# A change to a kernel

A Trainium2 kernel in Tile. Each change is traced through the code before it is run; then its result is given, and at the end why.

## The inputs

From the reference program:

~~~python
kernel_name = 'mk_adj_resnorm_d4_adj_64_a9a1d7'
~~~

The reference program's inputs, by name, type and shape:

~~~text
x: float32 [8, 2048, 64]
adj: float32 [2048, 2048]
L0_gnn_embedding: float32 [2048, 16]
L0_gnn_weight: float32 [16, 3, 64, 64]
L0_gnn_bias: float32 [16, 64]
L1_gnn_net_params: float32 [8192]
L2_gnn_weight_self: float32 [64, 64]
L2_gnn_weight_neighbor: float32 [64, 64]
L2_gnn_bias: float32 [64]
L3_gnn_weight: float32 [320, 64]
L3_gnn_bias: float32 [64]
~~~

## The kernel

This version passes the check below.

~~~python
from contextlib import ExitStack
import concourse.bass as bass
import concourse.tile as tile
from concourse import mybir
from concourse.bass import ts
from concourse.masks import make_identity
from concourse._compat import with_exitstack
F32 = mybir.dt.float32
AF = mybir.ActivationFunctionType
ALU = mybir.AluOpType
AX = mybir.AxisListType
PSUM = bass.MemoryType.PSUM
DRAM = bass.MemoryType.DRAM
P = 128
EPS = 1e-5
GW = 512
TG = GW // P
A11, A12, A22, S1, S2, S3, S4 = range(7)
DONE = (0, 3, 2, 1)
class Pump:
    def __init__(self):
        self.jobs = []
        self.rate = 1
        self.gate = None
        self.owed = 0
    def add(self, gen):
        self.jobs.append(gen)
    def mark(self):
        self.gate = self.jobs[-1] if self.jobs else None
    def pass_mark(self):
        while self.gate in self.jobs:
            self.step(1)
    def step(self, n=1):
        self.owed += n
        n, self.owed = int(self.owed), self.owed - int(self.owed)
        while n > 0 and self.jobs:
            try:
                next(self.jobs[0])
                n -= 1
            except StopIteration:
                self.jobs.pop(0)
    def drain(self):
        while self.jobs:
            self.step(1)
@with_exitstack
def kernel_body(
    ctx: ExitStack,
    tc: tile.TileContext,
    x: bass.AP,
    xT: bass.AP,
    blocks: bass.AP,
    emb: bass.AP,
    embT: bass.AP,
    w_l0: bass.AP,
    b_l0: bass.AP,
    w_l1: bass.AP,
    w_self: bass.AP,
    w_neigh: bass.AP,
    b_l2: bass.AP,
    w_l3: bass.AP,
    b_l3: bass.AP,
    out: bass.AP,
):
    nc = tc.nc
    N, BF = x.shape
    D = emb.shape[2]
    F = b_l0.shape[1]
    B = BF // F
    NT = N // P
    NG = N // GW
    NP = B // 2
    DH = D // 2
    RING = 4
    BLK = TG * GW
    big = ctx.enter_context(tc.tile_pool(name="big", bufs=1))
    const = ctx.enter_context(tc.tile_pool(name="const", bufs=1))
    small = ctx.enter_context(tc.tile_pool(name="small", bufs=1))
    ring = ctx.enter_context(tc.tile_pool(name="ring", bufs=RING))
    ring2 = None
    sums = ctx.enter_context(tc.tile_pool(name="sums", bufs=1))
    dram = ctx.enter_context(tc.tile_pool(name="dram", bufs=1, space=DRAM))
    t1T = dram.tile([NP, P, N], F32, tag="t1T", name="t1T")
    pump = Pump()
    first = ExitStack()
    xy = big.tile([P, NT, 2, BF], F32, tag="xy", name="xy")
    x_v = x.rearrange("(t p) c -> p t c", p=P)
    out_v = out.rearrange("(t p) c -> p t c", p=P)
    comb = [dram.tile([8, P, BLK], F32, tag=f"comb{q}", name=f"comb{q}") for q in range(7)]
    def slice_chunk(ns, j, parts=1):
        a = ring.tile([P, NG, TG * P], F32, tag="a", name="a")
        src = blocks[:, j, :, ns].rearrange("i p m n -> p i (m n)")
        for c in range(parts):
            cols = ts(c, TG * P // parts)
            nc.sync.dma_start(a[:, :, cols], src[:, :, cols])
        return a
    chunks = {}
    for j in range(NG):
        chunks[0, j] = slice_chunk(0, j, 1 if j else 2)
        for k in range(1 if j else TG):
            tq = slice(j * TG, (j + 1) * TG) if j else slice(k, k + 1)
            nc.scalar.dma_start(xy[:, tq, 0, :], x_v[:, tq, :])
    ident = const.tile([P, P], F32, tag="ident", name="ident")
    make_identity(nc, ident)
    W1A, W1B, W2N, W2S, W3X, W3A, W3AA = range(7)
    wd = const.tile([P, 7, P], F32, tag="wd", name="wd")
    b2 = const.tile([P, F], F32, tag="b2", name="b2")
    b3 = const.tile([P, F], F32, tag="b3", name="b3")
    def xcol(slot, t, p):
        return xy[:, t, slot, ts(p, 2 * F)]
    loads = 0
    banks = 0
    p_mm2 = None
    def load(q, s):
        nonlocal loads
        loads += 1
        pool = ring2 if ring2 is not None and loads > RING and loads % (RING + 3) > RING else ring
        a = pool.tile([P, TG, TG, P], F32, tag="a", name="a")
        if q in (A11, A12, A22) and s < 4:
            i, j = {A11: (0, 0), A12: (0, 2), A22: (2, 2)}[q]
            nc.sync.dma_start(a, blocks[i + s // 2, j + s % 2])
        else:
            nc.sync.dma_start(a, comb[q][s].rearrange("p (n m c) -> p n m c", n=TG, m=TG))
        return a
    def product(src, feature, between=None, rate=1, own=None):
        def quarter(h, c):
            return xy[:, h * NT // 2 : (h + 1) * NT // 2, src, c * 4 * F : (c + 1) * 4 * F]
        def add(out, a, b, op=ALU.add):
            nc.vector.tensor_tensor(out, a, b, op)
            return out
        def new_t():
            return sums.tile([P, NT // 2, 4 * F], F32, tag="T", name="T", bufs=3)
        def new_c():
            return sums.tile([P, 4, GW], F32, tag="C", name="C", bufs=4)
        def inner(q, b, finish):
            b11, b12, b21, b22 = (
                b[:, hm * TG : (hm + 1) * TG, ts(hc, 2 * F)] for hm in range(2) for hc in range(2)
            )
            def new():
                return sums.tile([P, TG, 2 * F], F32, tag="t", name="t", bufs=5)
            t1 = add(new(), b12, b11, ALU.subtract)
            t2 = add(new(), b22, t1, ALU.subtract)
            t3 = add(new(), b22, b12, ALU.subtract)
            t4 = add(new(), b21, t2, ALU.subtract)
            def mul(ps, s, xb, start, stop=True):
                a = load(q, s)
                for m in range(TG):
                    nc.tensor.matmul(
                        ps, xb[:, m, :], a[:, :, m, :], start=(start and m == 0),
                        stop=(m == TG - 1), skip_group_check=True,
                    )
                pump.step(pump.rate)
            def bank(n):
                nonlocal banks
                banks += 1
                pool = p_mm if p_mm2 is None or banks % 3 else p_mm2
                return pool.tile([P, GW], F32, tag="mm", name=f"mm{n}")
            pa, pb = bank("a"), bank("b")
            mul(pa, 0, b11, True)
            p1 = sums.tile([P, GW], F32, tag="p1", name="p1")
            nc.scalar.copy(p1, pa)
            mul(pb, 5, t2, True)
            u2 = add(sums.tile([P, GW], F32, tag="u2", name="u2"), pb, p1)
            mul(pa, 1, b21, False)
            finish(0, pa, None, None)
            mul(pb, 6, t3, False)
            u3 = add(sums.tile([P, GW], F32, tag="u3", name="u3"), pb, p1)
            pc = bank("c")
            mul(pc, 4, t1, True)
            finish(3, pc, u3, u3)
            mul(pb, 3, t4, False)
            finish(2, pb, p1, u3)
            mul(pc, 7, b22, False)
            finish(1, pc, u2, u2)
        def fresh(c):
            def finish(blk, ps, plus, tmp):
                if plus is None:
                    nc.scalar.copy(c[:, blk, :], ps)
                else:
                    add(c[:, blk, :], ps, plus)
            return finish
        def onto(c, base, give=None):
            def finish(blk, ps, plus, tmp):
                if plus is None:
                    add(c[:, blk, :], ps, base[:, blk, :])
                else:
                    add(tmp, ps, plus)
                    add(c[:, blk, :], tmp, base[:, blk, :])
                if give is not None:
                    hand_over(c, *give, blk)
            return finish
        def hand_over(c, ih, ch, blk):
            pump.add(feature(2 * ih + blk // 2, 2 * ch + blk % 2, c[:, blk, :]))
        def prior(ih, ch):
            if own is not None:
                for blk in DONE:
                    pump.add(own(2 * ih + blk // 2, 2 * ch + blk % 2))
        b11, b12, b21, b22 = (quarter(h, c) for h in range(2) for c in range(2))
        pump.pass_mark()
        u, v = new_c(), new_c()
        inner(A11, b11, fresh(u))
        t1 = add(new_t(), b12, b11, ALU.subtract)
        inner(S1, t1, fresh(v))
        pump.drain()
        pump.rate = rate
        if between is not None:
            between()
        t2 = add(new_t(), b22, t1, ALU.subtract)
        prior(0, 0)
        c = new_c()
        inner(A12, b21, onto(c, u, (0, 0)))
        t3 = add(new_t(), b22, b12, ALU.subtract)
        t4 = add(new_t(), b21, t2, ALU.subtract)
        prior(0, 1)
        prior(1, 0)
        inner(S2, t2, onto(u, u))
        c = new_c()
        add(c, u, v)
        inner(S4, b22, onto(c, c, (0, 1)))
        pump.mark()
        prior(1, 1)
        inner(S3, t3, onto(u, u))
        add(v, v, u)
        for blk in DONE:
            hand_over(v, 1, 1, blk)
        inner(A22, t4, onto(u, u, (1, 0)))
    def to_nodes(dst, pool, tiles, p, hT):
        pt = pool.tile([P, TG, P], F32, tag="pt", name="pt_n")
        for k in range(TG):
            nc.tensor.transpose(pt[:, k, :], hT[:, ts(k, P)], ident)
        nc.scalar.copy(xy[:, tiles, dst, ts(p, 2 * F)], pt)
    def layernorm(i, p0, n, slot, mean=False, store=False):
        cols = slice(p0 * 2 * F, (p0 + n) * 2 * F)
        tiles = slice(i * TG, (i + 1) * TG)
        shape = [P, TG, 2 * n, F]
        v = xy[:, tiles, slot, cols].rearrange("p t (b f) -> p t b f", f=F)
        def new(tag, shape=shape[:3], bufs=1):
            return small.tile(shape, F32, tag=f"{tag}{n}", name=tag, bufs=bufs)
        if mean:
            sm = new("sm")
            nc.vector.tensor_reduce(sm, v, AX.X, ALU.add)
            nc.vector.scalar_tensor_tensor(
                v, sm.unsqueeze(3).to_broadcast(shape), -1.0 / F, v, ALU.mult, ALU.add
            )
        sq = small.tile([P, TG, 4, F], F32, tag="sq", name="sq")[:, :, : 2 * n, :]
        nc.scalar.activation(sq, v, AF.Square)
        yield
        ss = new("ss")
        nc.vector.tensor_reduce(ss, sq, AX.X, ALU.add)
        nc.vector.tensor_scalar(ss, ss, 1.0 / F, EPS, ALU.mult, ALU.add)
        rs = new("rs")
        nc.vector.reciprocal(rs, ss)
        nc.scalar.activation(rs, rs, AF.Sqrt)
        nw = new("nw")
        nc.vector.tensor_tensor(nw, rs, rs, ALU.mult)
        nc.vector.scalar_tensor_tensor(nw, nw, -0.5, ss, ALU.mult, ALU.mult)
        nc.vector.scalar_tensor_tensor(rs, nw, 1.5, rs, ALU.add, ALU.mult)
        nc.vector.tensor_tensor(v, v, rs.unsqueeze(3).to_broadcast(shape), ALU.mult)
        if store:
            nc.sync.dma_start(out_v[:, tiles, cols], xy[:, tiles, slot, cols])
        yield
    def then(feature, slot, single=(), **kw):
        seen = set()
        def both(i, p, hT):
            yield from feature(i, p, hT)
            seen.add((i, p))
            if (i // 2, p // 2) in single:
                yield from layernorm(i, p, 1, slot, **kw)
            elif (i, p ^ 1) in seen:
                yield from layernorm(i, p - p % 2, 2, slot, **kw)
        return both
    if True:
        l0 = first.enter_context(tc.tile_pool(name="l0", bufs=1))
        e_sb = l0.tile([P, NT, D], F32, tag="e_sb", name="e_sb")
        nc.gpsimd.dma_start(e_sb, emb)
        wn = l0.tile([P, 3, D, F], F32, tag="wn", name="wn")
        def center(w, half=slice(0, P)):
            shape = list(w.shape)
            m = small.tile([P, shape[1]], F32, tag="wm", name="wm")[half]
            nc.vector.tensor_reduce(m, w, AX.X, ALU.add)
            nc.vector.scalar_tensor_tensor(
                w, m.unsqueeze(2).to_broadcast(shape), -1.0 / F, w, ALU.mult, ALU.add
            )
        def load_weights():
            for k in range(2):
                nc.sync.dma_start(wn[k * F : (k + 1) * F], w_l0.rearrange("n i d o -> i n d o"))
            nc.gpsimd.memset(wd, 0.0)
            w3 = l0.tile([P, 5, F], F32, tag="tT", name="w3", bufs=2)
            for k in range(2):
                half = slice(k * F, (k + 1) * F)
                for i, src in ((W1A, w_l1[0]), (W1B, w_l1[1]), (W2N, w_neigh), (W2S, w_self)):
                    nc.sync.dma_start(wd[half, i, half], src)
                nc.sync.dma_start(w3[half], w_l3.rearrange("(k i) o -> i k o", i=F))
            nc.sync.dma_start(b2, b_l2.to_broadcast([P, F]))
            nc.sync.dma_start(b3, b_l3.to_broadcast([P, F]))
            return w3
        def sum_weights(w3):
            nc.vector.tensor_tensor(wn[:, 0], wn[:, 0], wn[:, 2], ALU.subtract)
            nc.vector.tensor_scalar(wn[:, 2], wn[:, 2], 2.0, None, ALU.mult)
            for k in range(2):
                half = slice(k * F, (k + 1) * F)
                nc.vector.tensor_tensor(wd[half, W3A, half], w3[half, 1], w3[half, 3], ALU.add)
                nc.vector.tensor_tensor(w3[half, 2], w3[half, 2], w3[half, 4], ALU.add)
                nc.vector.tensor_tensor(wd[half, W3X, half], w3[half, 0], w3[half, 2], ALU.subtract)
                nc.vector.tensor_scalar(wd[half, W3AA, half], w3[half, 2], 2.0, None, ALU.mult)
            for k in range(2):
                half = slice(k * F, (k + 1) * F)
                center(wd[half, W2N:, half], half)
            for w in (W2S, W3X):
                nc.vector.tensor_tensor(wd[:, w, :], wd[:, w, :], ident, ALU.add)
            center(wn.rearrange("p n d o -> p (n d) o"))
            center(b2.unsqueeze(1))
            center(b3.unsqueeze(1))
        def prepare(ns, ch):
            def add(out, a, b, op=ALU.add):
                nc.vector.tensor_tensor(out, a, b, op)
            def keep(q, s0, src):
                dst = comb[q][s0 : s0 + 4].rearrange("s p (n c) -> p s n c", n=TG)
                nc.gpsimd.dma_start(dst[:, :, ns], src)
            def inner(q, q00, q01, q10, q11):
                s = sums.tile([P, 4, GW], F32, tag="C", name="si", bufs=4)
                add(s[:, 0], q10, q11)
                add(s[:, 1], s[:, 0], q00, ALU.subtract)
                add(s[:, 2], q00, q10, ALU.subtract)
                add(s[:, 3], q01, s[:, 1], ALU.subtract)
                keep(q, 4, s)
            def raw(I, J):
                return [ch[2 * J + b][:, 2 * I + a] for a in range(2) for b in range(2)]
            def outer(a, b, op):
                s = sums.tile([P, 2, 2, GW], F32, tag="T", name="so", bufs=3)
                for c in range(2):
                    add(s[:, :, c], a(c), b(c), op)
                return s
            def rq(I, J):
                return lambda c: ch[2 * J + c][:, 2 * I : 2 * I + 2]
            def sq(s):
                return lambda c: s[:, :, c]
            def put(q, s):
                flat = s.rearrange("p a b c -> p (a b) c")
                keep(q, 0, flat)
                inner(q, *(flat[:, k] for k in range(4)))
            inner(A11, *raw(0, 0))
            inner(A12, *raw(0, 1))
            inner(A22, *raw(1, 1))
            s1 = outer(rq(1, 0), rq(1, 1), ALU.add)
            put(S1, s1)
            s2 = outer(sq(s1), rq(0, 0), ALU.subtract)
            put(S2, s2)
            s4 = outer(rq(0, 1), sq(s2), ALU.subtract)
            put(S4, s4)
            s3 = outer(rq(0, 0), rq(1, 0), ALU.subtract)
            put(S3, s3)
        with tc.tile_pool(name="p_n", bufs=4, space=PSUM) as p_n, tc.tile_pool(
            name="p_tn", bufs=2, space=PSUM
        ) as p_tn, tc.tile_pool(name="p_b", bufs=1, space=PSUM) as p_b:
            bias0 = sums.tile([D, F], F32, tag="p1", name="bias0")
            nc.gpsimd.dma_start(bias0, b_l0)
            pb = p_b.tile([P, NT, F], F32, tag="pb", name="pb")
            for g in range(NG):
                eT = l0.tile([D, GW], F32, tag="xT", name="eT", bufs=2)
                nc.gpsimd.dma_start(eT, embT[:, ts(g, GW)])
                for k in range(TG):
                    nc.tensor.matmul(pb[:, g * TG + k, :], eT[:, ts(k, P)], bias0, start=True, stop=True)
            for ns in range(TG):
                tiles = slice(ns, NT, TG)
                ps = [p_n.tile([P, GW], F32, tag="mm", name="ps_n") for p in range(NP)]
                ch = [chunks.pop((ns, j)) for j in range(NG)]
                prepare(ns, ch)
                if ns == 1:
                    sum_weights(w3)
                for j in range(NG):
                    steps = [(p, m) for p in range(NP) for m in range(TG)]
                    if ns == 0 and j == 0:
                        steps = [(p, m) for m in range(TG) for p in range(NP)]
                    for k, (p, m) in enumerate(steps):
                        nc.tensor.matmul(
                            ps[p],
                            xcol(0, TG * j + m, p),
                            ch[j][:, :, ts(m, P)],
                            start=(j == 0 and m == 0),
                            stop=(j == NG - 1 and m == TG - 1),
                            skip_group_check=True,
                        )
                        if k % TG == TG - 1:
                            pump.step()
                    if ns == TG - 1:
                        v = xy[:, j * TG : (j + 1) * TG, 0, :].rearrange("p t (b f) -> p t b f", f=F)
                        bias = pb[:, j * TG : (j + 1) * TG, :].unsqueeze(2).to_broadcast([P, TG, B, F])
                        nc.vector.tensor_tensor(v, v, bias, ALU.add)
                        sm = small.tile([P, TG, B], F32, tag="xm", name="xm")
                        nc.vector.tensor_reduce(sm, v, AX.X, ALU.add)
                        nc.vector.scalar_tensor_tensor(
                            v, sm.unsqueeze(3).to_broadcast([P, TG, B, F]), -1.0 / F, v, ALU.mult, ALU.add
                        )
                for p in range(NP):
                    hT = sums.tile([P, GW], F32, tag=f"u{2 + p % 2}", name="hT")
                    nc.scalar.copy(hT, ps[p])
                    nc.sync.dma_start(
                        t1T[p].rearrange("f (i n c) -> f i n c", i=NG, n=TG)[:, :, ns],
                        hT.rearrange("f (i c) -> f i c", i=NG),
                    )
                    def back(p=p, hT=hT, tiles=tiles):
                        to_nodes(1, p_tn, tiles, p, hT)
                        yield
                    pump.add(back())
                if ns + 1 < TG:
                    for j in range(NG):
                        chunks[ns + 1, j] = slice_chunk(ns + 1, j)
                if ns == 0:
                    w3 = load_weights()
            pump.drain()
        p_mm = ctx.enter_context(tc.tile_pool(name="p_mm", bufs=2, space=PSUM))
        if True:
            p_y = first.enter_context(tc.tile_pool(name="p_y", bufs=3, space=PSUM))
            order = [
                (2 * ih + k // 2, 2 * ch + k % 2)
                for ih, ch in ((0, 0), (0, 1), (1, 1), (1, 0)) for k in DONE
            ]
            fetched = {}
            def fetch(k):
                if k < len(order):
                    i, p = order[k]
                    fetched[i, p] = [l0.tile([P, GW], F32, tag=n, name=n, bufs=2) for n in ("xT", "tT")]
                    for tile_, src in zip(fetched[i, p], (xT, t1T)):
                        nc.sync.dma_start(tile_, src[p][:, ts(i, GW)])
            def feature0(g, p, hT):
                if (g, p) == order[0]:
                    fetch(0)
                fetch(order.index((g, p)) + 1)
                terms = fetched.pop((g, p)) + [hT]
                for k in range(TG):
                    t = g * TG + k
                    acc = xy[:, t, 0, ts(p, 2 * F)].rearrange("p (b f) -> p b f", f=F)
                    s = l0.tile([P, DH, 2, F], F32, tag="s", name="s", bufs=2)
                    for h in range(2):
                        y = p_y.tile([P, 2, DH * F], F32, tag="y", name="y")
                        for n in range(3):
                            for b in range(2):
                                half = slice(b * F, (b + 1) * F)
                                nc.tensor.matmul(
                                    y[:, b, :], terms[n][half, ts(k, P)],
                                    wn[half, n, h * DH : (h + 1) * DH, :],
                                    start=(n == 0), stop=(n == 2),
                                )
                        for d in range(DH):
                            e = e_sb[:, t, h * DH + d : h * DH + d + 1]
                            if h == 0:
                                nc.vector.scalar_tensor_tensor(
                                    acc, y[:, :, ts(d, F)], e, acc, ALU.mult, ALU.add
                                )
                            else:
                                nc.scalar.activation(s[:, d], y[:, :, ts(d, F)], AF.Copy, scale=e)
                        if h == 0:
                            yield
                    n = DH // 2
                    while n:
                        nc.gpsimd.tensor_tensor(s[:, :n], s[:, :n], s[:, n : 2 * n], ALU.add)
                        n //= 2
                    nc.gpsimd.tensor_tensor(acc, acc, s[:, 0], ALU.add)
                    yield
            product(1, then(feature0, 0), rate=4)
    late = p_t = p_z = None
    def to_late():
        nonlocal late, p_t, p_z, p_mm2, ring2, loads
        first.close()
        late = ctx.enter_context(tc.tile_pool(name="late", bufs=1))
        ring2 = ctx.enter_context(tc.tile_pool(name="ring2", bufs=3))
        loads = 0
        p_mm2 = ctx.enter_context(tc.tile_pool(name="p_mm2", bufs=1, space=PSUM))
        p_t = ctx.enter_context(tc.tile_pool(name="p_t2", bufs=2, space=PSUM))
        p_z = ctx.enter_context(tc.tile_pool(name="p_z", bufs=2, space=PSUM))
    def pair_transposed(g, p, slot):
        pt = p_t.tile([P, GW], F32, tag="pt", name="pt2")
        for k in range(TG):
            nc.tensor.transpose(pt[:, ts(k, P)], xy[:, g * TG + k, slot, ts(p, 2 * F)], ident)
        xT = late.tile([P, GW], F32, tag="xT", name="xT", bufs=2)
        nc.scalar.copy(xT, pt)
        return xT
    def project(terms):
        z = p_z.tile([P, TG, P], F32, tag="z", name="z")
        for k in range(TG):
            for n, (aT, w) in enumerate(terms):
                nc.tensor.matmul(
                    z[:, k, :], aT[:, ts(k, P)], wd[:, w, :],
                    start=(n == 0), stop=(n == len(terms) - 1),
                )
        return z
    def part(g, p, slot):
        return xy[:, g * TG : (g + 1) * TG, slot, ts(p, 2 * F)]
    def feature1a(g, p, hT):
        nc.scalar.activation(part(g, p, 1), project([(hT, W1A)]), AF.Relu)
        yield
    def feature1b(g, p, hT):
        z = project([(hT, W1B)])
        nc.vector.scalar_tensor_tensor(part(g, p, 0), z, 0.0, part(g, p, 0), ALU.max, ALU.add)
        yield
    product(0, feature1a, to_late)
    product(1, then(feature1b, 0, mean=True))
    def own_term(slot, w, b):
        def own(g, p):
            xT = pair_transposed(g, p, slot)
            yield
            z = project([(xT, w)])
            bias = b.unsqueeze(1).unsqueeze(1).to_broadcast([P, TG, 2, F])
            nc.vector.tensor_tensor(
                part(g, p, 1).rearrange("p t (b f) -> p t b f", f=F),
                z.rearrange("p t (b f) -> p t b f", f=F), bias, ALU.add,
            )
            yield
        return own
    def add_term(g, p, hT, w):
        nc.vector.tensor_tensor(part(g, p, 1), project([(hT, w)]), part(g, p, 1), ALU.add)
    def feature2(g, p, hT):
        add_term(g, p, hT, W2N)
        yield
    product(0, then(feature2, 1), own=own_term(0, W2S, b2), rate=1.5)
    def feature3a(g, p, hT):
        to_nodes(0, p_t, slice(g * TG, (g + 1) * TG), p, hT)
        add_term(g, p, hT, W3A)
        yield
    def feature3(g, p, hT):
        add_term(g, p, hT, W3AA)
        yield
    product(1, feature3a, own=own_term(1, W3X, b3), rate=2)
    product(0, then(feature3, 1, single=[(1, 0)], store=True), rate=2)
    pump.drain()
def kernel(
    x, adj, L0_gnn_embedding, L0_gnn_weight, L0_gnn_bias, L1_gnn_net_params,
    L2_gnn_weight_self, L2_gnn_weight_neighbor, L2_gnn_bias, L3_gnn_weight, L3_gnn_bias,
):
    import numpy as np
    import concourse.bacc as bacc
    from concourse.bass_utils import run_bass_kernel_spmd
    x = np.asarray(x)
    B, N, F = x.shape
    cut = np.asarray(adj).reshape(4, 4, 128, 4, 4, 128)
    layout = [
        ("x", x.transpose(1, 0, 2).reshape(N, B * F)),
        ("xT", x.transpose(0, 2, 1).reshape(B // 2, 2 * F, N)),
        ("blocks", cut.transpose(0, 3, 5, 1, 4, 2)),
        ("emb", np.asarray(L0_gnn_embedding).reshape(N // 128, 128, -1).transpose(1, 0, 2)),
        ("embT", np.asarray(L0_gnn_embedding).T),
        ("w_l0", np.asarray(L0_gnn_weight).transpose(1, 2, 0, 3)),
        ("b_l0", np.asarray(L0_gnn_bias)),
        ("w_l1", np.asarray(L1_gnn_net_params).reshape(2, F, F)),
        ("w_self", np.asarray(L2_gnn_weight_self)),
        ("w_neigh", np.asarray(L2_gnn_weight_neighbor)),
        ("b_l2", np.asarray(L2_gnn_bias).reshape(1, F)),
        ("w_l3", np.asarray(L3_gnn_weight)),
        ("b_l3", np.asarray(L3_gnn_bias).reshape(1, F)),
    ]
    nc = bacc.Bacc("TRN2", target_bir_lowering=False, num_devices=1)
    arrays, args = {}, []
    for name, a in layout:
        a = np.ascontiguousarray(a)
        arrays[f"in_{name}"] = a
        args.append(
            nc.dram_tensor(f"in_{name}", a.shape, mybir.dt.from_np(a.dtype), kind="ExternalInput").ap()
        )
    args.append(nc.dram_tensor("out", (N, B * F), F32, kind="ExternalOutput").ap())
    with tile.TileContext(nc) as tc:
        kernel_body(tc, *args)
    r = run_bass_kernel_spmd(nc, [arrays], core_ids=[0])
    o = np.asarray(r.results[0]["out"])
    return np.ascontiguousarray(o.reshape(N, B, F).transpose(1, 0, 2))
~~~

## The check

Each version is built for the chip and then run in the instruction-level simulator with its race detector on. The run must end, and the outputs must be finite and agree with the reference within bounds. A version can fail by a data race, a semaphore race, a deadlock, NaN or inf, wrong values, a read of memory that it has not written, or a refusal by the build. The simulator fills memory that was never written with NaN and refuses most reads of bytes that still belong to an earlier tile. Tile gives a tile its slot at its first write; tiles of one tag take their slots in the order in which the code first writes them, while other ready work may be reordered; a deadlock over slots is found when the kernel is built. The race detector takes semaphore waits and drains, with what follows from them, as order. Queue order serves between TensorE's matmuls and transposes, except in the row-tile case below; on another engine it does not order a compute instruction's write after an earlier compute instruction's read, whatever the distance. It also counts as data races, when nothing orders them, two engines on one PSUM bank and 32-partition quadrant, reads included; two matmuls from different row tiles of one tiling mode into one bank and quadrant; and two Pool instructions in which different Q7 cores both read or both write the same 16 partitions, the cores being counted from each operand's start partition. A wait on an engine's compute instruction covers its earlier compute instructions. Most reads of SBUF or PSUM bytes last written under another tensor's name are refused, padding included.

## Change 1, to the kernel above

~~~diff
--- before.py
+++ after.py
@@ -70,7 +70,7 @@
     NG = N // GW
     NP = B // 2
     DH = D // 2
-    RING = 4
+    RING = 5
     BLK = TG * GW
     big = ctx.enter_context(tc.tile_pool(name="big", bufs=1))
     const = ctx.enter_context(tc.tile_pool(name="const", bufs=1))
@@ -85,28 +85,28 @@
     xy = big.tile([P, NT, 2, BF], F32, tag="xy", name="xy")
     x_v = x.rearrange("(t p) c -> p t c", p=P)
     out_v = out.rearrange("(t p) c -> p t c", p=P)
-    comb = [dram.tile([8, P, BLK], F32, tag=f"comb{q}", name=f"comb{q}") for q in range(7)]
-    def slice_chunk(ns, j, parts=1):
-        a = ring.tile([P, NG, TG * P], F32, tag="a", name="a")
-        src = blocks[:, j, :, ns].rearrange("i p m n -> p i (m n)")
-        for c in range(parts):
-            cols = ts(c, TG * P // parts)
-            nc.sync.dma_start(a[:, :, cols], src[:, :, cols])
-        return a
-    chunks = {}
-    for j in range(NG):
-        chunks[0, j] = slice_chunk(0, j, 1 if j else 2)
-        for k in range(1 if j else TG):
-            tq = slice(j * TG, (j + 1) * TG) if j else slice(k, k + 1)
-            nc.scalar.dma_start(xy[:, tq, 0, :], x_v[:, tq, :])
+    comb = [dram.tile([7, P, BLK], F32, tag=f"comb{q}", name=f"comb{q}") for q in range(7)]
+    def slice_chunk():
+        return ring.tile([P, NG, TG * P], F32, tag="a", name="a")
+    def load_slice(a, ns, j, rows=slice(0, NG)):
+        nc.sync.dma_start(a[:, rows], blocks[rows, j, :, ns].rearrange("i p m n -> p i (m n)"))
+    HT, HB = NT // 2, BF // 2
+    chunks = {(0, j): slice_chunk() for j in range(NG)}
+    for rows in (slice(0, NG // 2), slice(NG // 2, NG)):
+        for j in range(NG):
+            load_slice(chunks[0, j], 0, j, rows)
+    for c in range(2):
+        for h in range(2):
+            n = 4 if h == c == 0 else 1
+            for k in range(n):
+                tq = slice(h * HT + k * HT // n, h * HT + (k + 1) * HT // n)
+                nc.scalar.dma_start(xy[:, tq, 0, ts(c, HB)], x_v[:, tq, ts(c, HB)])
     ident = const.tile([P, P], F32, tag="ident", name="ident")
     make_identity(nc, ident)
     W1A, W1B, W2N, W2S, W3X, W3A, W3AA = range(7)
     wd = const.tile([P, 7, P], F32, tag="wd", name="wd")
     b2 = const.tile([P, F], F32, tag="b2", name="b2")
     b3 = const.tile([P, F], F32, tag="b3", name="b3")
-    def xcol(slot, t, p):
-        return xy[:, t, slot, ts(p, 2 * F)]
     loads = 0
     banks = 0
     p_mm2 = None
@@ -128,7 +128,7 @@
             nc.vector.tensor_tensor(out, a, b, op)
             return out
         def new_t():
-            return sums.tile([P, NT // 2, 4 * F], F32, tag="T", name="T", bufs=3)
+            return sums.tile([P, NT // 2, 4 * F], F32, tag="T", name="T", bufs=2)
         def new_c():
             return sums.tile([P, 4, GW], F32, tag="C", name="C", bufs=4)
         def inner(q, b, finish):
@@ -136,19 +136,21 @@
                 b[:, hm * TG : (hm + 1) * TG, ts(hc, 2 * F)] for hm in range(2) for hc in range(2)
             )
             def new():
-                return sums.tile([P, TG, 2 * F], F32, tag="t", name="t", bufs=5)
+                return sums.tile([P, TG, 2 * F], F32, tag="t", name="t", bufs=4)
             t1 = add(new(), b12, b11, ALU.subtract)
             t2 = add(new(), b22, t1, ALU.subtract)
             t3 = add(new(), b22, b12, ALU.subtract)
             t4 = add(new(), b21, t2, ALU.subtract)
-            def mul(ps, s, xb, start, stop=True):
-                a = load(q, s)
+            def mul(ps, s, xb, start, a=None):
+                if a is None:
+                    a = load(q, s)
                 for m in range(TG):
                     nc.tensor.matmul(
                         ps, xb[:, m, :], a[:, :, m, :], start=(start and m == 0),
                         stop=(m == TG - 1), skip_group_check=True,
                     )
                 pump.step(pump.rate)
+                return a
             def bank(n):
                 nonlocal banks
                 banks += 1
@@ -158,9 +160,11 @@
             mul(pa, 0, b11, True)
             p1 = sums.tile([P, GW], F32, tag="p1", name="p1")
             nc.scalar.copy(p1, pa)
-            mul(pb, 5, t2, True)
+            s2 = mul(pb, 5, t2, True)
             u2 = add(sums.tile([P, GW], F32, tag="u2", name="u2"), pb, p1)
-            mul(pa, 1, b21, False)
+            s4 = mul(pa, 1, b21, False)
+            for m in range(TG):
+                nc.gpsimd.tensor_tensor(s4[:, :, m, :], s4[:, :, m, :], s2[:, :, m, :], ALU.subtract)
             finish(0, pa, None, None)
             mul(pb, 6, t3, False)
             u3 = add(sums.tile([P, GW], F32, tag="u3", name="u3"), pb, p1)
@@ -169,7 +173,7 @@
             finish(3, pc, u3, u3)
             mul(pb, 3, t4, False)
             finish(2, pb, p1, u3)
-            mul(pc, 7, b22, False)
+            mul(pc, 7, b22, False, s4)
             finish(1, pc, u2, u2)
         def fresh(c):
             def finish(blk, ps, plus, tmp):
@@ -209,20 +213,20 @@
         c = new_c()
         inner(A12, b21, onto(c, u, (0, 0)))
         t3 = add(new_t(), b22, b12, ALU.subtract)
-        t4 = add(new_t(), b21, t2, ALU.subtract)
         prior(0, 1)
-        prior(1, 0)
         inner(S2, t2, onto(u, u))
+        add(t2, b21, t2, ALU.subtract)
         c = new_c()
         add(c, u, v)
         inner(S4, b22, onto(c, c, (0, 1)))
         pump.mark()
         prior(1, 1)
+        prior(1, 0)
         inner(S3, t3, onto(u, u))
         add(v, v, u)
         for blk in DONE:
             hand_over(v, 1, 1, blk)
-        inner(A22, t4, onto(u, u, (1, 0)))
+        inner(A22, t2, onto(u, u, (1, 0)))
     def to_nodes(dst, pool, tiles, p, hT):
         pt = pool.tile([P, TG, P], F32, tag="pt", name="pt_n")
         for k in range(TG):
@@ -284,7 +288,7 @@
             for k in range(2):
                 nc.sync.dma_start(wn[k * F : (k + 1) * F], w_l0.rearrange("n i d o -> i n d o"))
             nc.gpsimd.memset(wd, 0.0)
-            w3 = l0.tile([P, 5, F], F32, tag="tT", name="w3", bufs=2)
+            w3 = l1.tile([P, 5, F], F32, tag="w3", name="w3")
             for k in range(2):
                 half = slice(k * F, (k + 1) * F)
                 for i, src in ((W1A, w_l1[0]), (W1B, w_l1[1]), (W2N, w_neigh), (W2S, w_self)):
@@ -310,106 +314,167 @@
             center(wn.rearrange("p n d o -> p (n d) o"))
             center(b2.unsqueeze(1))
             center(b3.unsqueeze(1))
-        def prepare(ns, ch):
-            def add(out, a, b, op=ALU.add):
-                nc.vector.tensor_tensor(out, a, b, op)
-            def keep(q, s0, src):
-                dst = comb[q][s0 : s0 + 4].rearrange("s p (n c) -> p s n c", n=TG)
-                nc.gpsimd.dma_start(dst[:, :, ns], src)
-            def inner(q, q00, q01, q10, q11):
-                s = sums.tile([P, 4, GW], F32, tag="C", name="si", bufs=4)
-                add(s[:, 0], q10, q11)
-                add(s[:, 1], s[:, 0], q00, ALU.subtract)
-                add(s[:, 2], q00, q10, ALU.subtract)
-                add(s[:, 3], q01, s[:, 1], ALU.subtract)
-                keep(q, 4, s)
-            def raw(I, J):
-                return [ch[2 * J + b][:, 2 * I + a] for a in range(2) for b in range(2)]
-            def outer(a, b, op):
-                s = sums.tile([P, 2, 2, GW], F32, tag="T", name="so", bufs=3)
-                for c in range(2):
-                    add(s[:, :, c], a(c), b(c), op)
-                return s
-            def rq(I, J):
-                return lambda c: ch[2 * J + c][:, 2 * I : 2 * I + 2]
-            def sq(s):
-                return lambda c: s[:, :, c]
-            def put(q, s):
-                flat = s.rearrange("p a b c -> p (a b) c")
-                keep(q, 0, flat)
-                inner(q, *(flat[:, k] for k in range(4)))
-            inner(A11, *raw(0, 0))
-            inner(A12, *raw(0, 1))
-            inner(A22, *raw(1, 1))
-            s1 = outer(rq(1, 0), rq(1, 1), ALU.add)
-            put(S1, s1)
-            s2 = outer(sq(s1), rq(0, 0), ALU.subtract)
-            put(S2, s2)
-            s4 = outer(rq(0, 1), sq(s2), ALU.subtract)
-            put(S4, s4)
-            s3 = outer(rq(0, 0), rq(1, 0), ALU.subtract)
-            put(S3, s3)
+        def vadd(out, a, b, op=ALU.add):
+            nc.vector.tensor_tensor(out, a, b, op)
+            return out
+        def quarter(h, c):
+            return xy[:, h * HT : (h + 1) * HT, 0, ts(c, HB)]
+        b11, b12, b21, b22 = (quarter(h, c) for h in range(2) for c in range(2))
         with tc.tile_pool(name="p_n", bufs=4, space=PSUM) as p_n, tc.tile_pool(
             name="p_tn", bufs=2, space=PSUM
-        ) as p_tn, tc.tile_pool(name="p_b", bufs=1, space=PSUM) as p_b:
-            bias0 = sums.tile([D, F], F32, tag="p1", name="bias0")
-            nc.gpsimd.dma_start(bias0, b_l0)
+        ) as p_tn, tc.tile_pool(name="p_b", bufs=1, space=PSUM) as p_b, tc.tile_pool(
+            name="l1", bufs=1
+        ) as l1:
             pb = p_b.tile([P, NT, F], F32, tag="pb", name="pb")
-            for g in range(NG):
-                eT = l0.tile([D, GW], F32, tag="xT", name="eT", bufs=2)
-                nc.gpsimd.dma_start(eT, embT[:, ts(g, GW)])
-                for k in range(TG):
-                    nc.tensor.matmul(pb[:, g * TG + k, :], eT[:, ts(k, P)], bias0, start=True, stop=True)
+            def biases():
+                bias0 = sums.tile([D, 1, F], F32, tag="p1", name="bias0")
+                nc.sync.dma_start(bias0, b_l0.unsqueeze(1))
+                center(bias0, slice(0, D))
+                for g in range(NG):
+                    eT = sums.tile([D, GW], F32, tag="t", name="eT", bufs=4)
+                    nc.sync.dma_start(eT, embT[:, ts(g, GW)])
+                    for k in range(TG):
+                        nc.tensor.matmul(
+                            pb[:, g * TG + k, :], eT[:, ts(k, P)], bias0[:, 0], start=True, stop=True
+                        )
+            def add_bias(h, c):
+                v = quarter(h, c).rearrange("p t (b f) -> p t b f", f=F)
+                bias = pb[:, h * HT : (h + 1) * HT, :].unsqueeze(2).to_broadcast([P, HT, B // 2, F])
+                nc.vector.tensor_tensor(v, v, bias, ALU.add)
+            def zero_mean(t0, c):
+                v = xy[:, t0 : t0 + TG, 0, ts(c, HB)].rearrange("p t (b f) -> p t b f", f=F)
+                sm = small.tile([P, TG, B // 2], F32, tag="sm2", name="xm")
+                nc.vector.tensor_reduce(sm, v, AX.X, ALU.add)
+                nc.vector.scalar_tensor_tensor(
+                    v, sm.unsqueeze(3).to_broadcast([P, TG, B // 2, F]), -1.0 / F, v, ALU.mult, ALU.add
+                )
+                yield
+            tx = [sums.tile([P, HT, HB], F32, tag="C", name=f"tx{k}", bufs=4) for k in range(4)]
             for ns in range(TG):
-                tiles = slice(ns, NT, TG)
-                ps = [p_n.tile([P, GW], F32, tag="mm", name="ps_n") for p in range(NP)]
                 ch = [chunks.pop((ns, j)) for j in range(NG)]
-                prepare(ns, ch)
+                if ns + 1 < TG:
+                    for j in range(NG):
+                        chunks[ns + 1, j] = slice_chunk()
+                        load_slice(chunks[ns + 1, j], ns + 1, j)
+                if ns == 0:
+                    w3 = load_weights()
+                def raw(I, J):
+                    return lambda b: ch[2 * J + b][:, 2 * I : 2 * I + 2]
+                def part(s):
+                    return lambda b: s[:, :, b]
+                def outer(a, b, op):
+                    s = sums.tile([P, 2, 2, GW], F32, tag="T", name="so", bufs=2)
+                    for c in range(2):
+                        vadd(s[:, :, c], a(c), b(c), op)
+                    return part(s)
+                def keep(q, s0, n, src):
+                    dst = comb[q][s0 : s0 + n].rearrange("s p (n c) -> p s n c", n=TG)
+                    nc.gpsimd.dma_start(dst[:, :, ns], src)
+                def inner(q, col):
+                    (q00, q10), (q01, q11) = ([col(b)[:, a] for a in range(2)] for b in range(2))
+                    s = l1.tile([P, 3, GW], F32, tag="si", name="si", bufs=2)
+                    vadd(s[:, 0], q10, q11)
+                    vadd(s[:, 1], s[:, 0], q00, ALU.subtract)
+                    vadd(s[:, 2], q00, q10, ALU.subtract)
+                    keep(q, 4, 3, s)
+                def put(q, col):
+                    keep(q, 0, 1, col(0)[:, 0:1])
+                    for a in range(2):
+                        keep(q, 1 + 2 * a, 1, col(1)[:, a : a + 1])
+                    inner(q, col)
+                def mul(ps, col, xb, start, arriving=False):
+                    steps = [(pc, t) for pc in range(2) for t in range(HT)]
+                    if arriving:
+                        steps = [(pc, t) for t in range(HT) for pc in range(2)]
+                    for k, (pc, t) in enumerate(steps):
+                        nc.tensor.matmul(
+                            ps[:, ts(pc, 2 * P)], xb[:, t, ts(pc, 2 * F)],
+                            col(t // TG)[:, :, ts(t % TG, P)],
+                            start=(start and k == 0), stop=(t == HT - 1), skip_group_check=True,
+                        )
+                        if k % TG == TG - 1:
+                            pump.step(0.5)
+                def bank(n):
+                    return p_n.tile([P, GW], F32, tag="mm", name=f"n{n}")
+                def finish(blk, ps, plus):
+                    I, c = blk // 2, blk % 2
+                    tiles = slice(2 * I * TG + ns, (2 * I + 2) * TG, TG)
+                    hT = sums.tile([P, 2, 2, P], F32, tag="t", name="hT", bufs=4)
+                    flat = hT.rearrange("f q a n -> f (q a n)")
+                    if plus is None:
+                        nc.scalar.copy(flat, ps)
+                    else:
+                        vadd(flat, ps, plus)
+                    dst = t1T[2 * c : 2 * c + 2].rearrange("q f (i n c) -> f q i n c", i=NG, n=TG)
+                    for pc in range(2):
+                        nc.scalar.dma_start(dst[:, pc, 2 * I : 2 * I + 2, ns], hT[:, pc])
+                    def back():
+                        pt = p_tn.tile([P, 2, 2, P], F32, tag="pt", name="pt_n")
+                        for a in range(2):
+                            for pc in range(2):
+                                nc.tensor.transpose(pt[:, a, pc, :], hT[:, pc, a, :], ident)
+                        nc.scalar.copy(
+                            xy[:, tiles, 1, ts(c, HB)], pt.rearrange("p a q f -> p a (q f)")
+                        )
+                        yield
+                    pump.add(back())
+                last = ns == TG - 1
+                early = ns == 0
+                pa, pb_, pc_ = (bank(n) for n in "abc")
+                mul(pa, raw(0, 0), b11, True, early)
+                p1 = sums.tile([P, GW], F32, tag="p1", name="p1")
+                nc.scalar.copy(p1, pa)
+                inner(A11, raw(0, 0))
+                if early:
+                    mul(pa, raw(0, 1), b21, False)
+                    finish(0, pa, None)
+                    inner(A12, raw(0, 1))
+                    vadd(tx[0], b12, b11, ALU.subtract)
+                s1 = outer(raw(1, 0), raw(1, 1), ALU.add)
+                mul(pc_, s1, tx[0], True)
+                if early:
+                    vadd(tx[1], b22, tx[0], ALU.subtract)
+                s2 = outer(s1, raw(0, 0), ALU.subtract)
+                put(S1, s1)
+                if not early:
+                    mul(pa, raw(0, 1), b21, False)
+                    finish(0, pa, None)
+                if last:
+                    add_bias(0, 0)
+                    add_bias(0, 1)
+                    add_bias(1, 0)
+                mul(pb_, s2, tx[1], True)
+                u2 = vadd(sums.tile([P, GW], F32, tag="u2", name="u2"), pb_, p1)
+                if early:
+                    vadd(tx[2], b22, b12, ALU.subtract)
+                    vadd(tx[3], b21, tx[1], ALU.subtract)
+                s3 = outer(raw(0, 0), raw(1, 0), ALU.subtract)
+                put(S2, s2)
+                mul(pb_, s3, tx[2], False)
+                u3 = vadd(sums.tile([P, GW], F32, tag="u3", name="u3"), pb_, p1)
+                finish(3, pc_, u3)
+                s4 = outer(raw(0, 1), s2, ALU.subtract)
+                if not early:
+                    inner(A12, raw(0, 1))
+                inner(A22, raw(1, 1))
+                put(S3, s3)
+                mul(pb_, raw(1, 1), tx[3], False)
+                finish(2, pb_, p1)
+                put(S4, s4)
+                mul(pc_, s4, b22, False)
+                finish(1, pc_, u2)
+                if early:
+                    biases()
                 if ns == 1:
                     sum_weights(w3)
-                for j in range(NG):
-                    steps = [(p, m) for p in range(NP) for m in range(TG)]
-                    if ns == 0 and j == 0:
-                        steps = [(p, m) for m in range(TG) for p in range(NP)]
-                    for k, (p, m) in enumerate(steps):
-                        nc.tensor.matmul(
-                            ps[p],
-                            xcol(0, TG * j + m, p),
-                            ch[j][:, :, ts(m, P)],
-                            start=(j == 0 and m == 0),
-                            stop=(j == NG - 1 and m == TG - 1),
-                            skip_group_check=True,
-                        )
-                        if k % TG == TG - 1:
-                            pump.step()
-                    if ns == TG - 1:
-                        v = xy[:, j * TG : (j + 1) * TG, 0, :].rearrange("p t (b f) -> p t b f", f=F)
-                        bias = pb[:, j * TG : (j + 1) * TG, :].unsqueeze(2).to_broadcast([P, TG, B, F])
-                        nc.vector.tensor_tensor(v, v, bias, ALU.add)
-                        sm = small.tile([P, TG, B], F32, tag="xm", name="xm")
-                        nc.vector.tensor_reduce(sm, v, AX.X, ALU.add)
-                        nc.vector.scalar_tensor_tensor(
-                            v, sm.unsqueeze(3).to_broadcast([P, TG, B, F]), -1.0 / F, v, ALU.mult, ALU.add
-                        )
-                for p in range(NP):
-                    hT = sums.tile([P, GW], F32, tag=f"u{2 + p % 2}", name="hT")
-                    nc.scalar.copy(hT, ps[p])
-                    nc.sync.dma_start(
-                        t1T[p].rearrange("f (i n c) -> f i n c", i=NG, n=TG)[:, :, ns],
-                        hT.rearrange("f (i c) -> f i c", i=NG),
-                    )
-                    def back(p=p, hT=hT, tiles=tiles):
-                        to_nodes(1, p_tn, tiles, p, hT)
-                        yield
-                    pump.add(back())
-                if ns + 1 < TG:
-                    for j in range(NG):
-                        chunks[ns + 1, j] = slice_chunk(ns + 1, j)
-                if ns == 0:
-                    w3 = load_weights()
+            add_bias(1, 1)
             pump.drain()
+            for c in range(2):
+                for t0 in range(0, NT, TG):
+                    pump.add(zero_mean(t0, c))
         p_mm = ctx.enter_context(tc.tile_pool(name="p_mm", bufs=2, space=PSUM))
         if True:
+            l0y = first.enter_context(tc.tile_pool(name="l0y", bufs=1))
             p_y = first.enter_context(tc.tile_pool(name="p_y", bufs=3, space=PSUM))
             order = [
                 (2 * ih + k // 2, 2 * ch + k % 2)
@@ -419,7 +484,7 @@
             def fetch(k):
                 if k < len(order):
                     i, p = order[k]
-                    fetched[i, p] = [l0.tile([P, GW], F32, tag=n, name=n, bufs=2) for n in ("xT", "tT")]
+                    fetched[i, p] = [l0y.tile([P, GW], F32, tag=n, name=n, bufs=2) for n in ("xT", "tT")]
                     for tile_, src in zip(fetched[i, p], (xT, t1T)):
                         nc.sync.dma_start(tile_, src[p][:, ts(i, GW)])
             def feature0(g, p, hT):
@@ -430,7 +495,7 @@
                 for k in range(TG):
                     t = g * TG + k
                     acc = xy[:, t, 0, ts(p, 2 * F)].rearrange("p (b f) -> p b f", f=F)
-                    s = l0.tile([P, DH, 2, F], F32, tag="s", name="s", bufs=2)
+                    s = l0y.tile([P, DH, 2, F], F32, tag="s", name="s", bufs=2)
                     for h in range(2):
                         y = p_y.tile([P, 2, DH * F], F32, tag="y", name="y")
                         for n in range(3):
~~~

### Trace

1. Hunks in order.
 - RING goes 4 to 5 (tag "a", 8192 B slots).
 - `comb[q]` goes 8 to 7 planes. Chunk loads are split by row halves, x loads by column halves.
 - T bufs 3 to 2, t bufs 5 to 4.
 - `mul` returns its tile. GpSimd subtracts s2 from s4 in place and plane 7 is no longer loaded.
 - t4 becomes an in-place update of t2, and `prior(1, 0)` moves.
 - w3 moves to pool l1.
 - The first adjacency product becomes a seven-product scheme over p_n, si, T and C tiles.
 - Biases are centred and `zero_mean` jobs are pumped. xT, tT and s move to l0y.

2. Do the chunk and x loads cover everything? `blocks[rows, j, :, ns]` is [2,128,4,128], rearranged to [P,2,512], matching `a[:, rows]`. Rows 0:2 and 2:4 cover NG=4. For x, h=c=0 gives four pieces of two tiles; the other three (h, c) pairs each give one piece of eight tiles. All 16 tiles and 512 columns are written before use.

3. Are the comb planes complete? The `inner` of `product` loads 0, 5, 1, 6, 4, 3. `put` keeps `col(0)[:, 0:1]` (q00) at 0 and `col(1)[:, a : a + 1]` at 1 and 3 (q01, q11); `keep(q, 4, 3, s)` fills 4, 5, 6. Plane 2 is unwritten and no call loads it. For A11, A12 and A22, planes below 4 come from `blocks`. Each ns fills one quarter, so after ns=3 every loaded plane is whole.

4. Is plane 7 rebuilt correctly? Old plane 7 was q01 minus plane 5. `s4` is the plane 1 tile and `s2` the plane 5 tile, both [P,4,4,128], so `s4 - s2` over m=0..3 gives it. The operands are fp32 in SBUF, legal for GpSimd, and each core stays on its own partitions. The matmuls reading s4 precede the write and `mul(pc, 7, b22, False, s4)` follows it; Tile places those waits. Holding s4 across loads 6, 4, 3 needs few slots out of 5 and 3, and mul 7 needs no later load. Closed.

5. Does the in-place t2 break a source quarter? `inner(S2, t2, ...)` precedes `add(t2, b21, t2, SUBTRACT)`, giving b21 - t2. In the product with `own_term(1, ...)`, own jobs overwrite the source slot. The last read of b21 is now that add, and `prior(1, 0)` is added after it and after S4; its hand-over comes in A22, later still. `pump.mark` still covers quarters (0,0) and (0,1), which the next product reads before its drain. T has two slots: t3 takes t1's, whose last reader is the t2 add. Closed.

6. Is the new algebra right? pa holds A11·b11, copied to p1, then adds A12·b21: block 0. pc = S1·(b12-b11). pb = S2·tx1, so u2 = pb+p1; pb += S3·tx2, so u3 = pb+p1. Block 3 is pc+u3. pb += A22·tx3, and block 2 is pb+p1. pc += S4·b22, and block 1 is pc+u2. These are Winograd's forms with tx3 = b21-tx1.

7. Are two column halves in one bank safe? `start=(start and k == 0)`: k=0 clears the bank's bits and writes columns 0:255; the first matmul at pc=1 finds clear bits and overwrites 256:511. The Trainium skill's PSUM page permits first_mm only on the first matmul with disjoint columns. In both step orders k=0 and the first pc=1 matmul need the same t=0 x piece and chunk, so neither becomes ready sooner, and PE runs matmuls in program order. PSUM use is 4 + 2 + 2 = 8 banks.

8. Layout of `finish`: ps is (pc, a, n). For I=1, ns=3 the tiles are 11 and 15. `dst[:, pc, 2:4, 3]` is [f,2,128] against `hT[:, pc]`. The transposes write pt[a, pc], copied as (q f) into 256 columns. `back` closes over locals of its own `finish` call, so late binding does no harm.

9. Can T with two slots deadlock? Order: s1, s2, s3, s4. s3 takes s1's slot after `put(S1)`. s4 reads s2, so it must take s3's slot, while `put(S3, s3)` is written after s4. Does anything in put(S3) need s4? Its vector adds need s3 and an si slot; earlier si tiles are freed by their GpSimd DMAs; its keeps need only s3 and its own si tile. The s3 matmuls precede s4. So put(S3) is ready work that may go ahead of the blocked add, s3 is released, and s4 follows. No cycle, though it relies on the stated reordering.

10. Tag "t": each mul pumps 4×0.5 = 2 jobs. At `biases()` only block 1's hT awaits its transpose. Three slots serve eT; the fourth eT takes one freed by eT0's matmuls. The C tag holds tx0..3 in four slots until ns=3, and nothing else uses C there. Ring: chunk (1,0) takes the fifth slot, the rest wait for ns=0 chunks, whose readers need none of them. The next p1 waits for bias matmuls already ahead of it. Closed.

11. Bias timing in ns=3: b11 and b21 are multiplied before `add_bias(0,0)` and `(1,0)`; b12 is only in tx; `add_bias(1,1)` follows the b22 multiply. bias0 is centred over F, so subtracting x's mean later is equivalent. The `zero_mean` jobs precede feature0 jobs in the FIFO. "sm2" has the same [P,4,4] shape in both uses.

12. Space: p_y with p_mm fits eight banks at D=16, taken here. Per partition: xy 65536, const 4608, small about 4640, ring 40960, sums 16384+32768+8192+6144 = 63488, together 179232. l0 adds 13312: 192544. l1 adds 1280+12288: 206112. l0y instead adds 16384: 208928. Late: 179232+4096+24576 = 207904. The usable size is about 212992, and the kernel before needed about 211104. It fits. `part` is redefined only after its earlier closures have served.

13. Forecast: no fault found. The riskiest access is s4's first write into the two-slot T tag, closed by put(S3) depending on nothing from s4; next is the shared-bank start flag, closed by `start and k == 0`. A pass is expected.

Verdict before the run: it passes the check (chance of passing: 79 in 100).

### Result

The version passed the check. It also gave the right result on a Trainium2 chip.

## Why change 1 passed

A near version read memory that it had not written, or went out of bounds:

~~~text
RuntimeError: Attempt to read data for sbuf tensor xy_73 (id: 6) accessed memory that's partially uninitialized
~~~

From that version to this one:

~~~diff
--- before.py
+++ after.py
@@ -391,5 +391,5 @@
                             ps[:, ts(pc, 2 * P)], xb[:, t, ts(pc, 2 * F)],
                             col(t // TG)[:, :, ts(t % TG, P)],
-                            start=(start and t == 0), stop=(t == HT - 1), skip_group_check=True,
+                            start=(start and k == 0), stop=(t == HT - 1), skip_group_check=True,
                         )
                         if k % TG == TG - 1:
@@ -399,4 +399,5 @@
                 def finish(blk, ps, plus):
                     I, c = blk // 2, blk % 2
+                    tiles = slice(2 * I * TG + ns, (2 * I + 2) * TG, TG)
                     hT = sums.tile([P, 2, 2, P], F32, tag="t", name="hT", bufs=4)
                     flat = hT.rearrange("f q a n -> f (q a n)")
@@ -413,5 +414,4 @@
                             for pc in range(2):
                                 nc.tensor.transpose(pt[:, a, pc, :], hT[:, pc, a, :], ident)
-                        tiles = slice(2 * I * TG + ns, (2 * I + 2) * TG, TG)
                         nc.scalar.copy(
                             xy[:, tiles, 1, ts(c, HB)], pt.rearrange("p a q f -> p a (q f)")
~~~

The most fragile place is the deferred transpose job in `finish`. `back()` is a generator: `pump.add(back())` only queues it, and its body runs at a later `pump.step`. Its destination depends on `ns`, a loop variable outside `finish`. This version fixes it at call time with `tiles = slice(2 * I * TG + ns, (2 * I + 2) * TG, TG)` inside `finish`.

The near version evaluates the same line inside `back`. Each `mul` has 16 matmuls, calls `pump.step(0.5)` four times and so runs up to two jobs. The jobs of blocks 0, 3 and 2 run within their own trip. Block 1 is queued by `finish(1, pc_, u2)` after the last `mul`, so its job runs in the next trip's first `mul`, when `ns` is one higher. The job from ns=0 then writes tiles 1 and 5 instead of 0 and 4; the job from ns=3 runs in `pump.drain()` with `ns` still 3. Slot 1 of `xy`, tiles 0 and 4, columns 256 to 511, is never written. `product(1, ...)` likely reads it first in `t1 = add(new_t(), b12, b11, ALU.subtract)`, which fits the message's partially uninitialized `xy_73`. The rule comes from the code (Python late binding); the refusal of the read comes from the message. The other line that differs, `start and t == 0`, is a second fault of the near version: the start at `pc` = 1 clears the written-bits of columns 0 to 255 as well, so the next matmul there overwrites the partial sum. That gives wrong values but leaves no part of `xy` unwritten, so it does not explain this message.

The trace in hindsight. Step 8 decided the point that the message reports: `back` uses locals of its own `finish` call. Step 7 decided the near version's other fault, the start flag. It was brief, since it did not trace that block 1's job runs in the next trip. Step 10 states that leftover job at `biases()`. The result settles the doubts left in step 9, where the two-slot T tag relied on reordering, and in step 12, where the space total was near the limit: the build accepted both.

To carry over. When a change queues generator jobs from inside a loop, check for each loop variable whether it is read when the job is queued or when it runs, and find the job that is still queued when the trip ends.
